# A change to a kernel

A Trainium2 kernel in raw Bass. Each change is traced through the code before it is run; then its result is given, and at the end why.

## The inputs

The reference program's inputs, by name, type and shape:

~~~text
x: float32 [32, 32, 512]
cond_128: float32 [32, 128]
fside_S_0: float32 [32]
L0_cond_weight: float32 [32, 8, 9]
L0_cond_c_weight: float32 [32, 128]
L0_ffn_w_gate: float32 [8, 170, 64]
L0_ffn_w_up: float32 [8, 170, 64]
L0_ffn_w_down: float32 [8, 64, 170]
L1_cond_W0: float32 [128, 128]
L1_cond_b0: float32 [128]
L1_cond_W1: float32 [128, 128]
L1_cond_b1: float32 [128]
L1_cond_W2: float32 [128, 8]
L1_cond_b2: float32 [8]
L1_cond_weight: float32 [8, 32, 32, 1]
L1_cond_bias_k: float32 [8, 32]
L1_ffn_gate_w: float32 [32, 512]
L1_ffn_expert_w: float32 [32, 512, 512]
L1_ffn_expert_b: float32 [32, 512]
~~~

## The kernel

This version passes the check below. Parts that the changes do not touch are left out, as marked.

~~~python
import concourse.bass as bass
from concourse import mybir
from contextlib import ExitStack
F32 = mybir.dt.float32
F32R = mybir.dt.float32r
BF16 = mybir.dt.bfloat16
I32 = mybir.dt.int32
U32 = mybir.dt.uint32
ALU = mybir.AluOpType
ACT = mybir.ActivationFunctionType
AX = mybir.AxisListType
P = 128
NB, CH, D = 32, 32, 512
TOK = NB * CH
NT = TOK // P
NPT = P // CH
R = D // P
TAPS = 9
QW = P + 2
OCT = 8
IN8, HID8, OUT8 = D // OCT, 170, D // OCT
OB = P // OCT
HC = -(-HID8 // OB)
HALF = TOK // 2
TPH = NT // 2
BW = HC * IN8
KC = 8
E = 32
DC = D // P
U = 8
NW = 2 * U
EARLY, MIDDLE = 3, 12
LAG = 5
XU = 2
G0 = E // U
PACE = 12
CHUNKS = TOK // P
XMAX = 16
PADROW = 1 << 20
C_ID, C_IO, C_MK, C_TRI, C_THR, C_ONE = 0, 128, 160, 164, 196, 204
CF_W = C_ONE + P
B_UP, B_ONE = 0, P
CB_W = 2 * P
GROUPS = {
    "nets": (("cond", NB), ("cwt", CH), ("w0", P), ("w1", P), ("w2", KC), ("b01", 2), ("rows", CH + KC)),
    "mix": (("perm", OCT * P // 2), ("wrep", CH * KC), ("bkr", KC)),
    "kept": (("cbf", CB_W // 2), ("gwt", DC * E), ("rec", NT * 2 * 4)),
}
NETS, MIX, KEPT = (sum(w for _, w in GROUPS[g]) for g in ("nets", "mix", "kept"))
def split(ap, group):
    out, at = [], 0
    for _, w in GROUPS[group]:
        out.append(ap[:, at:at + w])
        at += w
    return out
def build_adaln_ffn(nc, a):
    ctx = ExitStack()
    with ctx:
        def dram(name, shape, dt):
            return nc.dram_tensor(name, shape, dt, kind="Internal").ap()
# ... lines 61 to 64 left out
        def region(size):
            at = cur[0]
            cur[0] += -(-size // 32) * 32
            assert cur[0] <= nc.sbuf_usable_end, (cur[0], nc.sbuf_usable_end)
            return at
        def put(name, shape, dt, at):
            return nc.alloc_sbuf_tensor_at(name, shape, dt, offset=at)
        def own(name, shape, dt):
            n = 4 if dt != BF16 else 2
            for s in shape[1:]:
                n *= s
            return put(name, shape, dt, region(n))
        class Cursor:
            def __init__(self, at, size):
                self.at, self.end = at, at + size
            def put(self, name, shape, dt):
                n = 4 if dt != BF16 else 2
                for s in shape[1:]:
                    n *= s
                t = put(name, shape, dt, self.at)
                self.at += -(-n // 32) * 32
                assert self.at <= self.end, name
                return t
        MB = R * HC * P * 4
        YB = R * TOK * 4
# ... lines 90 to 100 left out
        acc = own("acc", [P, NT, D], F32)
        r_t = region(4 * D * 4)
        stmp = put("stmp", [P, 2, D], F32, r_t)
        htmp = put("htmp", [P, 2, D], F32, r_t + 2 * D * 4)
        combT = put("combT", [E, NT, P], F32, r_t)
        r_yr = region(2 * D * 4)
        yv = put("yv", [P, 2, D], F32, r_yr)
        yT = own("yT", [P, DC, P], F32)
        su = Cursor(r_h, 2 * HC * HALF * 4)
        xp = su.put("xp", [P, NB, QW], F32)
        base = su.put("base", [P, 3, BW], F32)
        wc = su.put("wc", [P, 3, P], F32)
        nets = su.put("nets", [P, NETS], F32)
        cb = su.put("cb", [P, NB, CH], F32)
        diag = su.put("diag", [NB, NB, CH], F32)
        sel = su.put("sel", [NB, NT, P], F32)
        cond, cwt, w0s, w1s, w2s, b01, rows = split(nets[:], "nets")
        h1, h2 = (su.put(n, [P, NB], F32) for n in ("h1", "h2"))
        asum = su.put("asum", [P, 3], F32)
        low = put("low", [P, BW], F32, r_t)
        sw = Cursor(r_w, EARLY * DC * D * 4)
        tern = sw.put("tern", [P, 3, BW], BF16)
        mix = sw.put("mix", [P, MIX], F32)
        perm, wrep, bkr = split(mix[:], "mix")
        perm = perm.bitcast(BF16).rearrange("p (k o) -> p k o", k=OCT)
        wrep = wrep.rearrange("p (o k) -> p o k", k=KC)
        prod = sw.put("prod", [P, CH, KC], F32)
        aggt = sw.put("aggt", [P, CH], F32)
        convt = put("convt", [P, 2, R, P], F32, r_yr)
        ex = Cursor(r_w, EARLY * DC * D * 4 + 2 * MB + 2 * YB + 2 * HC * HALF * 4 + HC * D * 4)
        wbuf = ex.put("wbuf", [P, NW, DC, D], F32)
        yg = [ex.put(f"yg{i}", [P, D], F32) for i in range(U)]
        xT = [ex.put(f"xT{i}", [P, DC, P], F32) for i in range(2)]
        res = [ex.put(f"res{i}", [P, D], F32) for i in range(U)]
        recs = ex.put("recs", [P, E + XU, 4], I32)
        cf = own("cf", [P, CF_W], F32)
# ... lines 137 to 149 left out
        aggb = own("aggb", [P, NT], F32)
        wsc = own("wsc", [P, 3], F32)
        thr = own("thr", [P, 3], F32)
        nthr = own("nthr", [P, 3], F32)
        sud = own("sud", [P, 1], F32)
        lg = own("lg", [P, E], F32)
        mx = own("mx", [P, 8], F32)
# ... lines 157 to 167 left out
        before = own("before", [E, XMAX], F32)
        lst = own("lst", [1, 2 * XMAX + 1 + XMAX], F32)
        todo = own("todo", [1, 2 * XMAX + 1], I32)
        bank = [ctx.enter_context(nc.psum_tensor(f"bank{i}", [P, 512], F32)) for i in range(8)]
        CONV = bank[0:2]
        CBB = bank[2:4]
        PG, PU = bank[2:4], bank[5:7]
        PD = (bank[4], bank[7])
        G, UU, DN = bank[0:2], bank[2:4], bank[5:7]
        BY, BT = bank[4], bank[7]
        EBB = (DN[0], G[1], UU[1], DN[1])
        XT, RS = bank[0:2], bank[2:4]
        def LG(j):
            return DN[0] if j == TPH - 1 else G[0]
        def PS(j):
            return DN[0] if j in (TPH - 2, TPH - 1) else UU[0]
        def sem(name):
            return ctx.enter_context(nc.semaphore(name))
        wc_in, cf_in, nets_in, mix_in, sel_in, kept_in, eb_in, base_in = (
            sem(s) for s in ("wc_in", "cf_in", "nets_in", "mix_in", "sel_in", "kept_in", "eb_in", "base_in"))
        XPG = (0, 1, 2, 4, 8)
        xp_in = [sem(f"xp_in{g}") for g in range(len(XPG) - 1)]
        acc_in = sem("acc_in")
        pads_in = sem("pads_in")
        w_in = [sem(f"w_in{u}") for u in range(U)]
        dve_chain, act_chain = sem("dve_chain"), sem("act_chain")
        ctx_mm, diag_done, cb_mm, cb_done = (sem(s) for s in ("ctx_mm", "diag_done", "cb_mm", "cb_done"))
        h1_mm, h1_done, h2_mm, h2_done = (sem(s) for s in ("h1_mm", "h1_done", "h2_mm", "h2_done"))
        att_mm, att_max, att_exp, att_done = (sem(s) for s in ("att_mm", "att_max", "att_exp", "att_done"))
        attx_mm, attx_done, mix_done = (sem(s) for s in ("attx_mm", "attx_done", "mix_done"))
        asum_done, scale_mm, tern_done = (sem(s) for s in ("asum_done", "scale_mm", "tern_done"))
        pg_mm, pg_done, pu_mm, pu_done, pd_mm, pd_done = (sem(s) for s in ("pg_mm", "pg_done", "pu_mm", "pu_done", "pd_mm", "pd_done"))
        conv_mm, convt_done, y0hi_done, y0lo_done = (sem(s) for s in ("conv_mm", "convt_done", "y0hi_done", "y0lo_done"))
        g_mm, u_mm, silu_done, h_done, hhi_done, hlo_done = (sem(s) for s in ("g_mm", "u_mm", "silu_done", "h_done", "hhi_done", "hlo_done"))
        d_mm, acc_done = sem("d_mm"), sem("acc_done")
        y_mm, y_done, yt_mm, yt_done, lg_mm = (sem(s) for s in ("y_mm", "y_done", "yt_mm", "yt_done", "lg_mm"))
        y_stored = [sem(f"y_stored{i}") for i in range(2)]
        gap_done, th_done, choice_done, pos_mm, slots_done, combt_done, eb_mm, acc2_done = (
            sem(s) for s in ("gap_done", "th_done", "choice_done", "pos_mm", "slots_done", "combt_done", "eb_mm", "acc2_done"))
        recs_out = sem("recs_out")
        combt_mm, amat_done = sem("combt_mm"), sem("amat_done")
        cnt_mm, more_done, incl_mm, before_done, list_mm, todo_done = (
            sem(s) for s in ("cnt_mm", "more_done", "incl_mm", "before_done", "list_mm", "todo_done"))
        recs_in, src_ready, dst_ready = sem("recs_in"), sem("src_ready"), sem("dst_ready")
        further_in = [sem(f"further_in{u}") for u in range(XU)]
        yg_in = [sem(f"yg_in{b}") for b in range(U)]
        res_out = sem("res_out")
        yg_zero, pool_steps, sp_steps = sem("yg_zero"), sem("pool_steps"), sem("sp_steps")
        xt_mm, xt_done, r_mm, res_done = (sem(s) for s in ("xt_mm", "xt_done", "r_mm", "res_done"))
        out_base = sem("out_base")
        ident = cf[:, C_ID:C_ID + P]
        iota = cf[:, C_IO:C_IO + E]
        bmask = cf[:, C_MK:C_MK + NPT]
        ones = cf[:, C_ONE:C_ONE + P]
        block = ctx.enter_context(nc.Block())
        TABLES = 2 * OCT
        BATCHES = [(g, b) for g in range(2, NT) for b in range(NPT)]
        def batches_by(i):
            return min(len(BATCHES), (i + 1) * len(BATCHES) // (TABLES - 1))
        CONV_BESIDE = {i // 2: BATCHES[batches_by(i) - 1][0] if BATCHES[batches_by(i) - 1][1] == NPT - 1 else BATCHES[batches_by(i) - 1][0] - 1
                       for i in range(TABLES) if batches_by(i) // NPT > batches_by(i - 1) // NPT}
        @block.sync
        def _(sp):
            sp.dma_start(wc[:], a["wc"]).then_inc(wc_in, 16)
            for n, (g0, g1) in enumerate(zip(XPG, XPG[1:])):
                sp.dma_start(xp[:, NPT * g0:NPT * g1], a["xp"][:, NPT * g0:NPT * g1]).then_inc(xp_in[n], 16)
                if n == 0:
                    sp.dma_start(base[:], a["base"]).then_inc(base_in, 16)
            sp.dma_start(sel[:], a["sel"]).then_inc(sel_in, 16)
            sp.dma_start(kept[:], a["kept"]).then_inc(kept_in, 16)
            sp.dma_start(eb[:], a["eb"]).then_inc(eb_in, 16)
            sp.dma_start(acc[:], a["x"].rearrange("(j p) d -> p j d", p=P)).then_inc(acc_in, 16)
            sp.dma_start(slots.rearrange("(c p e) w -> p c (e w)", p=P, e=E),
                         a["pads"].unsqueeze(1).to_broadcast([P, CHUNKS + 1, 4 * E])).then_inc(pads_in, 16)
            def load_w(e, b, u):
                for c in range(DC):
                    sp.dma_start(wbuf[:, bass.ds(b, 1), c], a["w"][bass.ds(e, 1), :, c].rearrange("a p d -> p a d")).then_inc(w_in[u], 16)
            sp.wait_ge(pd_mm, OCT)
            sp.wait_ge(mix_done, NT)
            for t in range(EARLY):
                load_w(t, t, t % U)
            def store_y(j):
                sp.wait_ge(y_done, j + 1)
                sp.dma_start(y_tab[P * j:P * (j + 1)], yv[:, j % 2]).then_inc(y_stored[j % 2], 16)
# ... lines 252 to 273 left out
            def load_further(e, c, u):
                sp.dma_start(recs[:, E + u], slots_v[bass.ds(c, 1), :, bass.ds(e, 1), :].rearrange("c p e w -> (c p) (e w)")).then_inc(further_in[u], 16)
# ... lines 276 to 305 left out
        def _(pool):
# ... lines 307 to 309 left out
            pool.wait_ge(pads_in, 16)
            pool.wait_ge(kept_in, 16)
            for j in range(NT):
                if j == NT - 2:
# ... lines 314 to 318 left out
                for k in range(2):
                    pool.indirect_dma_start(out=slots, out_offset=bass.IndirectOffsetOnAxis(ap=sid[:, j, k:k + 1], axis=0),
                                            in_=rec[:, j, k], in_offset=None).then_inc(recs_out, 16)
            for i in range(2):
                pool.wait_ge(y_stored[i], NT // 2 * 16)
            last_token, last_row = pool.to_reg(TOK - 1), pool.to_reg(TOK + P - 1)
            def gather(t, b):
                pool.wait_ge(src_ready, t + 1)
                pool.sem_inc(pool_steps, 1)
                pool.indirect_dma_start(out=yg[b][:], out_offset=None, in_=y_tab,
                                        in_offset=bass.IndirectOffsetOnAxis(ap=src[:, b:b + 1].bitcast(U32), axis=0),
                                        bounds_check=last_token, oob_is_err=False).then_inc(yg_in[b], 16)
            def scatter(t, b):
                pool.wait_ge(res_done, t + 1)
                if not (isinstance(t, int) and t == 0):
                    pool.wait_ge(res_out, t * 16)
                pool.sem_inc(pool_steps, 1)
                pool.indirect_dma_start(out=a["out"], out_offset=bass.IndirectOffsetOnAxis(ap=dst[:, b, 0:1].bitcast(U32), axis=0),
                                        in_=res[b][:], in_offset=None, compute_op=ALU.add,
                                        bounds_check=last_row).then_inc(res_out, 16)
            for t in range(U):
# ... lines 340 to 355 left out
            with pool.If(bodies > 0):
                with pool.Fori(1, bodies + 1) as g:
                    for u in range(XU):
                        gather(g * XU + (E + u), u)
                    for u in range(XU):
                        scatter(g * XU + (E + u), u)
        @block.scalar
        def _(act):
            chain = [0]
            def link(ins):
                chain[0] += 1
                ins.then_inc(act_chain, 1)
                act.wait_ge(act_chain, chain[0])
            act.dma_start(nets[:], a["nets"]).then_inc(nets_in, 16)
            act.dma_start(cf[:], a["cf"]).then_inc(cf_in, 16)
            act.dma_start(mix[:], a["mix"]).then_inc(mix_in, 16)
            act.wait_ge(base_in, 16)
            for m in range(3):
                if m:
                    act.wait_ge(asum_done, m)
                nc.scalar.activation(low[:], base[:, m], ACT.Abs, accum_out=asum[:, m:m + 1]).then_inc(asum_done, 1)
            for hm, bcol, h, hd in ((h1_mm, 0, h1, h1_done), (h2_mm, 1, h2, h2_done)):
                act.wait_ge(hm, 1)
                nc.scalar.activation(h[:], BY[:, NB * bcol:NB * (bcol + 1)], ACT.Gelu, bias=b01[:, bcol:bcol + 1]).then_inc(hd, 1)
                if bcol == 0:
                    act.wait_ge(cb_mm, 1)
                    for h_ in range(2):
                        nc.scalar.activation(cb[:].rearrange("p n c -> p (n c)")[:, 512 * h_:512 * (h_ + 1)], CBB[h_][:], ACT.Copy).then_inc(cb_done, 1)
            def conv_hi(g):
                act.wait_ge(convt_done, g + 1)
                nc.scalar.activation(y0hi[:, :, P * g:P * (g + 1)], convt[:, g % 2], ACT.Copy).then_inc(y0hi_done, 1)
            def gate_table(k):
                act.wait_ge(pg_mm, k + 1)
                for h_ in range(2):
                    v = nc.scalar.activation(mg[:, 2 * h_:2 * h_ + 2, :, OB * k:OB * (k + 1)],
                                             PG[h_][:, 0:BW // 2].rearrange("p (r c o) -> p r c o", r=2, o=OB), ACT.Copy)
                v.then_inc(pg_done, 1)
            def down_table(k):
                act.wait_ge(pd_mm, k + 1)
                for h_, (c0, c1) in enumerate(((0, 6), (6, HC))):
                    v = nc.scalar.activation(md[:, c0:c1, OUT8 * k:OUT8 * (k + 1)],
                                             PD[h_][:, 0:(c1 - c0) * OUT8].rearrange("p (c o) -> p c o", o=OUT8), ACT.Copy)
                v.then_inc(pd_done, 1)
            conv_hi(0)
            for g in range(NT):
# ... lines 401 to 405 left out
                if g == 1:
                    act.wait_ge(att_max, 1)
                    nc.scalar.activation(att[:], BY[0:NB, 64:64 + KC], ACT.Exp, bias=sm[:, 1:2], accum_out=sm[:, 2:3]).then_inc(att_exp, 1)
                if g == 4:
                    act.wait_ge(attx_mm, 1)
                    nc.scalar.activation(attx[:].rearrange("p g k -> p (g k)"), BT[:, 64:64 + NT * KC], ACT.Copy).then_inc(attx_done, 1)
            def silu(n):
                act.wait_ge(g_mm, n + 1)
                if n >= 2:
                    act.wait_ge(h_done, n - 1)
                nc.scalar.activation(stmp[:, n % 2], G[n % 2][:], ACT.Silu, scale=wsc[:, 0:1]).then_inc(silu_done, 1)
            def hid_hi(n):
                act.wait_ge(h_done, n + 1)
                nc.scalar.activation(hhi[:, n % HC], htmp[:, n % 2], ACT.Copy).then_inc(hhi_done, 1)
            def y_evac(j):
                act.wait_ge(y_mm, j + 1)
                if j == 0:
                    act.wait_ge(y0lo_done, NT)
                if j >= 2:
                    act.wait_ge(y_stored[j % 2], j // 2 * 16)
                    act.wait_ge(yt_mm, j - 1)
                nc.scalar.activation(yv[:, j % 2], BY[:], ACT.Identity, bias=aggb[:, j:j + 1]).then_inc(y_done, 1)
            def yt_evac(j):
                act.wait_ge(yt_mm, j + 1)
                if j >= 1:
                    act.wait_ge(lg_mm, j)
                nc.scalar.activation(yT[:].rearrange("p c t -> p (c t)"), BT[:], ACT.Copy).then_inc(yt_done, 1)
            def combt_evac(half):
                act.wait_ge(combt_mm, half + 1)
                if half == 0:
                    act.wait_ge(hlo_done, 2 * HC)
                nc.scalar.activation(combT[:, TPH * half:TPH * (half + 1)].rearrange("e j t -> e (j t)"),
                                     (G[1], BY)[half][0:E, :], ACT.Copy).then_inc(combt_done, 1)
            def weight_tanh(j):
                act.wait_ge(gap_done, j + 1)
                nc.scalar.activation(th, gap, ACT.Tanh, scale=0.5).then_inc(th_done, 1)
            act.wait_ge(tern_done, 3)
            for half in range(2):
                for c in range(HC):
                    n = half * HC + c
                    if half == 0 and 1 <= c <= OCT:
                        down_table(c - 1)
                    silu(n)
# ... lines 449 to 472 left out
            def evac(t, b):
                act.wait_ge(dst_ready, t + 1)
                act.wait_ge(r_mm, t + 1)
                nc.scalar.activation(res[b][:], RS[b % 2][:], ACT.Copy, scale=dst[:, b, 1:2].bitcast(F32)).then_inc(res_done, 1)
            for t in range(U):
                evac(t, t)
# ... lines 479 to 486 left out
                with act.Fori(1, bodies + 1) as g:
                    for u in range(XU):
                        evac(g * XU + (E + u), u)
        @block.vector
        def _(dve):
            chain = [0]
            def link(*results):
                for ins in results:
                    chain[0] += 1
                    ins.then_inc(dve_chain, 1)
                dve.wait_ge(dve_chain, chain[0])
            dve.wait_ge(cf_in, 16)
            dve.wait_ge(ctx_mm, 1)
            nc.vector.tensor_tensor(diag[:], BT[0:NB, 0:CH].unsqueeze(1).to_broadcast([NB, NB, CH]),
                                    ident[0:NB, 0:NB].unsqueeze(2).to_broadcast([NB, NB, CH]), ALU.mult).then_inc(diag_done, 1)
            dve.wait_ge(scale_mm, 1)
            nc.vector.tensor_scalar(wsc[:], BT[:, 32:35], 1.0 / (OCT * HID8 * IN8), None, ALU.mult).then_inc(dve_chain, 1)
            chain[0] += 1
            dve.wait_ge(dve_chain, chain[0])
            nc.vector.tensor_scalar(thr[:], wsc[:], 0.5, None, ALU.mult).then_inc(dve_chain, 1)
            nc.vector.tensor_scalar(nthr[:], wsc[:], -0.5, None, ALU.mult).then_inc(dve_chain, 1)
            nc.vector.tensor_tensor(sud[:], wsc[:, 1:2], wsc[:, 2:3], ALU.mult).then_inc(dve_chain, 1)
            chain[0] += 3
            dve.wait_ge(dve_chain, chain[0])
            def quantize(m):
                link(nc.vector.tensor_scalar(low[:], base[:, m], nthr[:, m:m + 1], None, ALU.is_lt))
                nc.vector.scalar_tensor_tensor(tern[:, m], base[:, m], thr[:, m:m + 1], low[:], ALU.is_gt, ALU.subtract).then_inc(tern_done, 1)
                dve.wait_ge(tern_done, m + 1)
            def conv_evac(g):
                dve.wait_ge(conv_mm, g + 1)
                if g == 0:
                    dve.wait_ge(cb_done, 2)
                if g >= 2:
                    dve.wait_ge(y0hi_done, g - 1)
                    dve.wait_ge(y0lo_done, g - 1)
                nc.vector.tensor_tensor(convt[:, g % 2].rearrange("p r (n c) -> p r n c", c=CH),
                                        CONV[g % 2][:].rearrange("p (n r c) -> p r n c", n=NPT, c=CH),
                                        cb[:, NPT * g:NPT * (g + 1)].unsqueeze(1).to_broadcast([P, R, NPT, CH]), ALU.add).then_inc(convt_done, 1)
            def up_table(k):
                dve.wait_ge(pu_mm, k + 1)
                for h_ in range(2):
                    v = nc.vector.tensor_copy(mu[:, 2 * h_:2 * h_ + 2, :, OB * k:OB * (k + 1)],
                                              PU[h_][:, 0:BW // 2].rearrange("p (r c o) -> p r c o", r=2, o=OB))
                v.then_inc(pu_done, 1)
            def mixed_kernel(t):
                link(nc.vector.tensor_tensor(prod[:], wrep, attx[:, t].unsqueeze(1).to_broadcast([P, CH, KC]), ALU.mult))
                link(nc.vector.tensor_reduce(aggt[:], prod[:], AX.X, ALU.add))
                nc.vector.tensor_tensor(bd[:, t].rearrange("p (b o) -> p b o", b=NPT),
                                        aggt[:].unsqueeze(1).to_broadcast([P, NPT, CH]),
                                        bmask.unsqueeze(2).to_broadcast([P, NPT, CH]), ALU.mult).then_inc(mix_done, 1)
                dve.wait_ge(mix_done, t + 1)
            quantize(0)
            conv_evac(0)
            quantize(1)
            conv_evac(1)
            for g in range(NT):
                up_table(g)
                if g in CONV_BESIDE:
                    conv_evac(CONV_BESIDE[g])
                if g == 0:
                    quantize(2)
                if g == 1:
                    dve.wait_ge(att_mm, 1)
                    link(nc.vector.reduce_max(sm[:, 0:1], BY[0:NB, 64:64 + KC], axis=AX.X))
                    nc.vector.tensor_scalar(sm[:, 1:2], sm[:, 0:1], -1.0, None, ALU.mult).then_inc(att_max, 1)
                if g == 2:
                    dve.wait_ge(att_exp, 1)
                    link(nc.vector.reciprocal(sm[:, 3:4], sm[:, 2:3]))
                    nc.vector.tensor_scalar(att[:], att[:], sm[:, 3:4], None, ALU.mult).then_inc(att_done, 1)
                if g == NT - 1:
                    dve.wait_ge(attx_done, 1)
                    dve.wait_ge(mix_in, 16)
                    link(nc.vector.tensor_tensor(prod[:, 0:NT, :], attx[:], bkr.unsqueeze(1).to_broadcast([P, NT, KC]), ALU.mult))
                    link(nc.vector.tensor_reduce(aggb[:], prod[:, 0:NT, :], AX.X, ALU.add))
            def hidden(n):
                dve.wait_ge(silu_done, n + 1)
                dve.wait_ge(u_mm, n + 1)
                if n >= 2:
                    dve.wait_ge(hhi_done, n - 1)
                    dve.wait_ge(hlo_done, n - 1)
                nc.vector.tensor_tensor(htmp[:, n % 2], UU[n % 2][:], stmp[:, n % 2], ALU.mult).then_inc(h_done, 1)
            def hid_lo(n):
                dve.wait_ge(hhi_done, n + 1)
                nc.vector.tensor_tensor(hlo[:, n % HC], htmp[:, n % 2], hhi[:, n % HC].bitcast(F32), ALU.subtract).then_inc(hlo_done, 1)
            def acc_evac(j):
                if j == 0:
                    dve.wait_ge(acc_in, 16)
                dve.wait_ge(d_mm, j + 1)
                nc.vector.scalar_tensor_tensor(acc[:, j], DN[j % 2][:], sud[:, 0:1], acc[:, j], ALU.mult, ALU.add).then_inc(acc_done, 1)
            def choose(j):
                dve.wait_ge(lg_mm, j + 1)
                link(nc.vector.max(mx[:], LG(j)[:, 0:E]))
                nc.vector.tensor_tensor(gap, mx[:, 0:1], mx[:, 1:2], ALU.subtract).then_inc(gap_done, 1)
                link(nc.vector.max_index(ix[:], mx[:], LG(j)[:, 0:E]))
                link(nc.vector.tensor_scalar(oh[:, 0], iota, ix[:, 0:1], None, ALU.is_equal),
                     nc.vector.tensor_scalar(oh[:, 1], iota, ix[:, 1:2], None, ALU.is_equal))
                nc.vector.tensor_tensor(amat[:, j], oh[:, 0], oh[:, 1], ALU.add).then_inc(amat_done, 1)
            def weigh(j):
                dve.wait_ge(th_done, j + 1)
                link(*(nc.vector.tensor_scalar(rec[:, j, k, 2:3].bitcast(F32), th, s, 0.5, ALU.mult, ALU.add) for k, s in ((0, 0.5), (1, -0.5))))
                link(nc.vector.tensor_scalar(comb[:, j], oh[:, 0], rec[:, j, 0, 2:3].bitcast(F32), None, ALU.mult))
                nc.vector.scalar_tensor_tensor(comb[:, j], oh[:, 1], rec[:, j, 1, 2:3].bitcast(F32), comb[:, j], ALU.mult, ALU.add).then_inc(choice_done, 1)
            def place(j):
                dve.wait_ge(pos_mm, j + 1)
                link(nc.vector.scalar_tensor_tensor(lg[:], PS(j)[:, E:2 * E], float(E), iota, ALU.mult, ALU.add))
                for k in range(2):
                    link(nc.vector.scalar_tensor_tensor(junk[:], iota, ix[:, k:k + 1], lg[:], ALU.is_equal, ALU.mult, accum_out=sidf[:, k:k + 1]))
                nc.vector.tensor_copy(sid[:, j], sidf[:]).then_inc(slots_done, 1)
                dve.wait_ge(slots_done, j + 1)
            def add_bias(j):
                dve.wait_ge(eb_mm, j + 1)
                nc.vector.tensor_tensor(acc[:, j], acc[:, j], EBB[j % TPH][:], ALU.add).then_inc(acc2_done, 1)
            dve.wait_ge(kept_in, 16)
            for half in range(2):
                for c in range(HC):
# ... lines 602 to 641 left out
            def xt_evac(i, u, first=False):
                dve.wait_ge(xt_mm, i + 1)
                if not first:
                    dve.wait_ge(r_mm, i - 1)
                nc.vector.tensor_copy(xT[u % 2][:].rearrange("p c t -> p (c t)"), XT[u % 2][:]).then_inc(xt_done, 1)
            def take_src(r, u):
                nc.vector.tensor_copy(src[:, u:u + 1], recs[:, bass.ds(r, 1), 0]).then_inc(src_ready, 1)
            def take_dst(r, u, scattered=None):
                if scattered is not None:
                    dve.wait_ge(res_out, scattered)
                nc.vector.tensor_copy(dst[:, u], recs[:, bass.ds(r, 1), 1:3].rearrange("p a w -> p (a w)")).then_inc(dst_ready, 1)
            xt_evac(0, 0, True)
            take_src(U, 0)
            xt_evac(1, 1, True)
            take_src(U + 1, 1)
            dve.wait_ge(cnt_mm, 1)
            link(nc.vector.tensor_copy(cnt, BY[0:E, 0:1]))
            nc.vector.tensor_scalar(junk[0:E, 0:8], cf[0:E, C_THR:C_THR + 8], cnt, 0.0, ALU.is_lt, ALU.add, accum_out=more[:]).then_inc(more_done, 1)
            dve.wait_ge(incl_mm, 1)
            link(nc.vector.tensor_copy(incl, BY[0:E, 0:1]))
            nc.vector.tensor_scalar(before[:], iota[0:E, 0:XMAX], incl, None, ALU.is_ge).then_inc(before_done, 1)
            dve.wait_ge(list_mm, 1)
            ends = lst[:, 2 * XMAX + 1:]
            link(nc.vector.tensor_copy(lst[:, 0:2 * XMAX + 1], BY[0:1, 0:2 * XMAX + 1]))
            link(nc.vector.tensor_scalar(ends, lst[:, 0:XMAX], float(E), None, ALU.is_ge))
            link(nc.vector.tensor_tensor(lst[:, 0:XMAX], lst[:, 0:XMAX], ends, ALU.subtract))
            link(nc.vector.scalar_tensor_tensor(lst[:, XMAX:2 * XMAX], iota[0:1, 0:XMAX], 1.0, lst[:, XMAX:2 * XMAX], ALU.add, ALU.subtract))
            link(nc.vector.scalar_tensor_tensor(junk[0:1, 0:XMAX], ends, float(CHUNKS), lst[:, XMAX:2 * XMAX], ALU.mult, ALU.max))
            link(nc.vector.tensor_copy(lst[:, XMAX:2 * XMAX], junk[0:1, 0:XMAX]))
            link(nc.vector.tensor_scalar(junk[0:1, 0:XMAX // XU - 1], cf[0:1, C_IO + XU:C_IO + XMAX:XU], lst[:, 2 * XMAX:2 * XMAX + 1], 0.0, ALU.is_lt, ALU.add,
                                         accum_out=lg[0:1, 0:1]))
            nc.vector.tensor_copy(todo[:, 2 * XMAX:2 * XMAX + 1], lg[0:1, 0:1]).then_inc(dve_chain, 1)
            chain[0] += 1
            link(nc.vector.tensor_copy(todo[:, 0:2 * XMAX], lst[:, 0:2 * XMAX]))
            nc.vector.engine_nop().then_inc(todo_done, 1)
            for t in range(2, U):
# ... lines 678 to 701 left out
        def _(pe):
            mm = nc.tensor.matmul
            def conv(g, b):
                if b == 0 and g in XPG:
                    pe.wait_ge(xp_in[XPG.index(g)], 16)
                if b == 0 and g >= 2:
                    pe.wait_ge(convt_done, g - 1)
                for s in range(3):
                    v = mm(CONV[g % 2][:, P * b:P * (b + 1)], xp[:, NPT * g + b, s:s + P], wc[:, s], start=(s == 0), stop=(s == 2))
                if b == NPT - 1:
                    v.then_inc(conv_mm, 1)
            def table(k, m, banks, made, used):
                if k >= 1:
                    pe.wait_ge(used, k)
                cut = BW // 2 if m < 2 else 6 * OUT8
                for h_, (c0, c1) in enumerate(((0, cut), (cut, BW))):
                    v = mm(banks[h_][:, 0:c1 - c0], perm[:, k], tern[:, m, c0:c1], start=True, stop=True)
                v.then_inc(made, 1)
            pe.wait_ge(wc_in, 16)
            for b in range(NPT):
                conv(0, b)
            pe.wait_ge(nets_in, 16)
            pe.wait_ge(cf_in, 16)
            mm(BT[0:NB, 0:CH], cond, cwt, start=True, stop=False)
            mm(BT[0:NB, 0:CH], ones[0:1, 0:NB], rows[0:1, 0:CH], start=False, stop=True).then_inc(ctx_mm, 1)
            mm(BY[:, 0:NB], w0s, cond, start=True, stop=True).then_inc(h1_mm, 1)
            for b in range(NPT):
                conv(1, b)
            pe.wait_ge(diag_done, 1)
            pe.wait_ge(asum_done, 3)
            mm(BT[:, 32:35], ones, asum[:], start=True, stop=True).then_inc(scale_mm, 1)
            for h_ in range(2):
                v = mm(CBB[h_][:], ones[0:NB, :], diag[:].rearrange("b n c -> b (n c)")[:, 512 * h_:512 * (h_ + 1)], start=True, stop=True)
            v.then_inc(cb_mm, 1)
            pe.wait_ge(h1_done, 1)
            mm(BY[:, NB:2 * NB], w1s, h1[:], start=True, stop=True).then_inc(h2_mm, 1)
            pe.wait_ge(cb_done, 2)
            pe.wait_ge(mix_in, 16)
            for g in range(OCT):
                for m, banks, made, used in ((0, PG, pg_mm, pg_done), (1, PU, pu_mm, pu_done)):
                    if g == 0:
                        pe.wait_ge(tern_done, m + 1)
                    table(g, m, banks, made, used)
                    for tile, b in BATCHES[batches_by(2 * g + m - 1):batches_by(2 * g + m)]:
                        conv(tile, b)
                if g == 0:
                    pe.wait_ge(h2_done, 1)
                    mm(BY[0:NB, 64:64 + KC], h2[:], w2s, start=True, stop=False)
                    mm(BY[0:NB, 64:64 + KC], ones[0:1, 0:NB], rows[0:1, CH:CH + KC], start=False, stop=True).then_inc(att_mm, 1)
                if g == 3:
                    pe.wait_ge(sel_in, 16)
                    pe.wait_ge(att_done, 1)
                    for t in range(NT):
                        v = mm(BT[:, 64 + KC * t:64 + KC * (t + 1)], sel[:, t], att[:], start=True, stop=True)
                    v.then_inc(attx_mm, 1)
            pe.wait_ge(convt_done, NT)
            pe.wait_ge(pg_done, OCT)
            pe.wait_ge(pu_done, OCT)
            def hidden(n, half):
                c = n % HC
# ... lines 762 to 764 left out
                for banks, tab, used, made in ((G, mg, silu_done, g_mm), (UU, mu, h_done, u_mm)):
                    if n >= 2:
                        pe.wait_ge(used, n - 1)
                    for r in range(R):
                        for part, y in enumerate((y0hi, y0lo)):
                            v = mm(banks[n % 2][:], tab[:, r, c], y[:, r, HALF * half:HALF * (half + 1)],
                                   start=(r == 0 and part == 0), stop=(r == R - 1 and part == 1))
                    v.then_inc(made, 1)
            def y(j):
                pe.wait_ge(acc_done, j + 1)
                if j >= 1:
                    pe.wait_ge(y_done, j)
                mm(BY[:], bd[:, j], acc[:, j], start=True, stop=True).then_inc(y_mm, 1)
            def yt(j):
                pe.wait_ge(y_done, j + 1)
                if j >= 1:
                    pe.wait_ge(yt_done, j)
                for c in range(DC):
                    v = nc.tensor.transpose(BT[:, P * c:P * (c + 1)], yv[:, j % 2, P * c:P * (c + 1)], ident)
                v.then_inc(yt_mm, 1)
            def logits(j):
                pe.wait_ge(yt_done, j + 1)
                if j >= 1:
                    pe.wait_ge(amat_done, j)
                if j == TPH - 1:
                    pe.wait_ge(slots_done, j)
                for c in range(DC):
                    v = mm(LG(j)[:, 0:E], yT[:, c], gwt[:, c], start=(c == 0), stop=(c == DC - 1))
                v.then_inc(lg_mm, 1)
            def positions(j):
                pe.wait_ge(amat_done, j + 1)
                if j >= 1:
                    pe.wait_ge(slots_done, j)
                for t in range(j):
                    mm(PS(j)[:, E:2 * E], cbf[:, B_ONE:B_ONE + P], amat[:, t], start=(t == 0), stop=False)
                mm(PS(j)[:, E:2 * E], cbf[:, B_UP:B_UP + P], amat[:, j], start=(j == 0), stop=True).then_inc(pos_mm, 1)
            def bias(j):
                if j >= TPH:
                    pe.wait_ge(acc2_done, j - TPH + 1)
                mm(EBB[j % TPH][:], combT[:, j], eb[:], start=True, stop=True).then_inc(eb_mm, 1)
            L = TPH - 1
            beside_hidden = {0: (y, L), 1: (positions, L - 1), 2: (yt, L), 4: (logits, L), 7: (positions, L)}
            def beside_down(j):
                t = j % TPH
                return {**({1: (y, j - 1), 4: (yt, j - 1), 8: (logits, j - 1)} if t >= 1 else {}),
                        **({6: (positions, j - 2)} if t >= 2 else {})}
            def weights_across(half):
                pe.wait_ge(choice_done, (half + 1) * TPH)
                if half == 1:
                    pe.wait_ge(y_done, NT)
                for t in range(TPH):
                    v = nc.tensor.transpose((G[1], BY)[half][0:E, P * t:P * (t + 1)], comb[:, TPH * half + t], ident)
                v.then_inc(combt_mm, 1)
            def down(j):
# ... lines 819 to 826 left out
                for c in range(HC):
# ... lines 828 to 830 left out
                    for part, h in enumerate((hhi, hlo)):
                        v = mm(DN[j % 2][:], h[:, c, P * t:P * (t + 1)], md[:, c], start=(c == 0 and part == 0), stop=(c == HC - 1 and part == 1))
                    if c == HC - 1:
                        v.then_inc(d_mm, 1)
# ... lines 835 to 837 left out
            for half in range(2):
                for c in range(HC):
                    if half == 1 and c == 1:
                        pe.wait_ge(amat_done, TPH - 1)
                    hidden(half * HC + c, half)
                    if half == 0 and c < OCT:
                        if c == 0:
                            pe.wait_ge(attx_done, 1)
                            pe.wait_ge(tern_done, 3)
                        table(c, 2, PD, pd_mm, pd_done)
                    if half == 1 and c in beside_hidden:
                        step, tile = beside_hidden[c]
                        step(tile)
                pe.wait_ge(pd_done, OCT)
                for t in range(TPH):
                    down(half * TPH + t)
            y(NT - 1)
            pe.wait_ge(eb_in, 16)
            pe.wait_ge(combt_done, 1)
            bias(0)
            yt(NT - 1)
            positions(NT - 2)
            logits(NT - 1)
            for j in range(1, TPH):
                bias(j)
            positions(NT - 1)
            weights_across(1)
            pe.wait_ge(combt_done, 2)
            for j in range(TPH, NT):
                bias(j)
            def transposes(t, n, b, first=False):
                pe.wait_ge(yg_in[b], n * 16)
                if not first:
                    pe.wait_ge(xt_done, t - 1)
                for c in range(DC):
                    v = nc.tensor.transpose(XT[b % 2][:, P * c:P * (c + 1)], yg[b][:, P * c:P * (c + 1)], ident)
                v.then_inc(xt_mm, 1)
            def product(t, n, b, u, first=False):
                pe.wait_ge(xt_done, t + 1)
                pe.wait_ge(w_in[u], n * 64)
                if not first:
                    pe.wait_ge(res_done, t - 1)
                for c in range(DC):
                    v = mm(RS[u % 2][:], xT[u % 2][:, c], wbuf[:, bass.ds(b, 1), c].rearrange("p a d -> p (a d)"), start=(c == 0), stop=(c == DC - 1))
                v.then_inc(r_mm, 1)
            transposes(0, 1, 0, True)
            pe.wait_ge(acc2_done, NT)
            for j in range(NT):
                v = mm(BY[0:E, 0:1], amat[:, j], cbf[:, B_ONE:B_ONE + 1], start=(j == 0), stop=(j == NT - 1))
            v.then_inc(cnt_mm, 1)
            transposes(1, 1, 1, True)
            product(0, 1, 0, 0, True)
            pe.wait_ge(more_done, 1)
            mm(BY[0:E, 0:1], cf[0:E, C_TRI:C_TRI + E], more[:], start=True, stop=True).then_inc(incl_mm, 1)
            pe.wait_ge(before_done, 1)
            mm(BY[0:1, 0:XMAX], ones[0:E, 0:1], before[:], start=True, stop=True)
            mm(BY[0:1, XMAX:2 * XMAX], more[:], before[:], start=True, stop=True)
            mm(BY[0:1, 2 * XMAX:2 * XMAX + 1], more[:], ones[0:E, 0:1], start=True, stop=True).then_inc(list_mm, 1)
            for t in range(2, U):
                transposes(t, 1, t)
# ... lines 898 to 919 left out
def layouts(i):
# ... lines 921 to 940 left out
    def hidden_pad(w, axis):
        shape = list(w.shape)
        shape[axis] = HC * OB
        p = np.zeros(shape, f)
        p[tuple(slice(0, n) for n in w.shape)] = w
        return p
    base = np.zeros((P, 3, BW), f)
# ... lines 948 to 958 left out
    o["wrep"] = np.tile(i["L1_cond_weight"][..., 0].transpose(2, 1, 0), (NPT, 1, 1))
    o["bkr"] = np.tile(i["L1_cond_bias_k"].T, (NPT, 1))
# ... lines 961 to 963 left out
    def bf16_bits(v):
        return (np.ascontiguousarray(v).view(np.uint32) >> 16).astype(np.uint16).reshape(P, -1).view(f)
# ... lines 966 to 969 left out
    S = np.zeros((OCT, OCT, OCT), f)
    S[0, 0, 0] = 1
    for n in range(1, OCT):
        S[0, n, n] = S[n, 0, n] = 1
        S[n, n, 0] = -1
# ... lines 975 to 1008 left out
def kernel(**inputs):
    import numpy as np
    import concourse.bacc as bacc
    from concourse.bass_utils import run_bass_kernel_spmd
    arrays = layouts({k: np.asarray(v) for k, v in inputs.items()})
    nc = bacc.Bacc("TRN2", target_bir_lowering=False, num_devices=1)
    a = {k: nc.dram_tensor(f"in_{k}", v.shape, mybir.dt.from_np(v.dtype), kind="ExternalInput").ap() for k, v in arrays.items()}
    a["out"] = nc.dram_tensor("out", (TOK + P, D), F32, kind="ExternalOutput").ap()
    build_adaln_ffn(nc, a)
    r = run_bass_kernel_spmd(nc, [{f"in_{k}": v for k, v in arrays.items()}], core_ids=[0])
    return r.results[0]["out"][0:TOK].reshape(NB, CH, D)
~~~

## The check

Each version is built for the chip and then run in the instruction-level simulator with its race detector on. The run must end, and the outputs must be finite and agree with the reference within bounds. A version can fail by a data race, a semaphore race, a deadlock, NaN or inf, wrong values, a read of memory that it has not written, or a refusal by the build. The simulator fills memory that was never written with NaN and refuses most reads of bytes that still belong to an earlier tile. The race detector takes semaphore waits and drains, with what follows from them, as order. Queue order serves between TensorE's matmuls and transposes, except in the row-tile case below; on another engine it does not order a compute instruction's write after an earlier compute instruction's read, whatever the distance. It also counts as data races, when nothing orders them, two engines on one PSUM bank and 32-partition quadrant, reads included; two matmuls from different row tiles of one tiling mode into one bank and quadrant; and two Pool instructions in which different Q7 cores both read or both write the same 16 partitions, the cores being counted from each operand's start partition. A wait on an engine's compute instruction covers its earlier compute instructions. Most reads of SBUF or PSUM bytes last written under another tensor's name are refused, padding included.

## Change 1, to the kernel above

~~~diff
--- before.py
+++ after.py
@@ -183,8 +183,9 @@
             return DN[0] if j in (TPH - 2, TPH - 1) else UU[0]
         def sem(name):
             return ctx.enter_context(nc.semaphore(name))
-        wc_in, cf_in, nets_in, mix_in, sel_in, kept_in, eb_in, base_in = (
-            sem(s) for s in ("wc_in", "cf_in", "nets_in", "mix_in", "sel_in", "kept_in", "eb_in", "base_in"))
+        wc_in, cf_in, nets_in, mix_in, sel_in, kept_in, eb_in = (
+            sem(s) for s in ("wc_in", "cf_in", "nets_in", "mix_in", "sel_in", "kept_in", "eb_in"))
+        base_in = [sem(f"base_in{m}") for m in range(3)]
         XPG = (0, 1, 2, 4, 8)
         xp_in = [sem(f"xp_in{g}") for g in range(len(XPG) - 1)]
         acc_in = sem("acc_in")
@@ -195,7 +196,7 @@
         h1_mm, h1_done, h2_mm, h2_done = (sem(s) for s in ("h1_mm", "h1_done", "h2_mm", "h2_done"))
         att_mm, att_max, att_exp, att_done = (sem(s) for s in ("att_mm", "att_max", "att_exp", "att_done"))
         attx_mm, attx_done, mix_done = (sem(s) for s in ("attx_mm", "attx_done", "mix_done"))
-        asum_done, scale_mm, tern_done = (sem(s) for s in ("asum_done", "scale_mm", "tern_done"))
+        asum_done, scale_mm, thr_done, tern_done = (sem(s) for s in ("asum_done", "scale_mm", "thr_done", "tern_done"))
         pg_mm, pg_done, pu_mm, pu_done, pd_mm, pd_done = (sem(s) for s in ("pg_mm", "pg_done", "pu_mm", "pu_done", "pd_mm", "pd_done"))
         conv_mm, convt_done, y0hi_done, y0lo_done = (sem(s) for s in ("conv_mm", "convt_done", "y0hi_done", "y0lo_done"))
         g_mm, u_mm, silu_done, h_done, hhi_done, hlo_done = (sem(s) for s in ("g_mm", "u_mm", "silu_done", "h_done", "hhi_done", "hlo_done"))
@@ -232,7 +233,9 @@
             for n, (g0, g1) in enumerate(zip(XPG, XPG[1:])):
                 sp.dma_start(xp[:, NPT * g0:NPT * g1], a["xp"][:, NPT * g0:NPT * g1]).then_inc(xp_in[n], 16)
                 if n == 0:
-                    sp.dma_start(base[:], a["base"]).then_inc(base_in, 16)
+                    for m in range(3):
+                        sp.dma_start(base[:, m], a["base"][:, m]).then_inc(base_in[m], 16)
+                    sp.dma_start(mix[:], a["mix"]).then_inc(mix_in, 16)
             sp.dma_start(sel[:], a["sel"]).then_inc(sel_in, 16)
             sp.dma_start(kept[:], a["kept"]).then_inc(kept_in, 16)
             sp.dma_start(eb[:], a["eb"]).then_inc(eb_in, 16)
@@ -368,9 +371,8 @@
                 act.wait_ge(act_chain, chain[0])
             act.dma_start(nets[:], a["nets"]).then_inc(nets_in, 16)
             act.dma_start(cf[:], a["cf"]).then_inc(cf_in, 16)
-            act.dma_start(mix[:], a["mix"]).then_inc(mix_in, 16)
-            act.wait_ge(base_in, 16)
             for m in range(3):
+                act.wait_ge(base_in[m], 16)
                 if m:
                     act.wait_ge(asum_done, m)
                 nc.scalar.activation(low[:], base[:, m], ACT.Abs, accum_out=asum[:, m:m + 1]).then_inc(asum_done, 1)
@@ -499,15 +501,12 @@
             dve.wait_ge(ctx_mm, 1)
             nc.vector.tensor_tensor(diag[:], BT[0:NB, 0:CH].unsqueeze(1).to_broadcast([NB, NB, CH]),
                                     ident[0:NB, 0:NB].unsqueeze(2).to_broadcast([NB, NB, CH]), ALU.mult).then_inc(diag_done, 1)
-            dve.wait_ge(scale_mm, 1)
-            nc.vector.tensor_scalar(wsc[:], BT[:, 32:35], 1.0 / (OCT * HID8 * IN8), None, ALU.mult).then_inc(dve_chain, 1)
-            chain[0] += 1
-            dve.wait_ge(dve_chain, chain[0])
-            nc.vector.tensor_scalar(thr[:], wsc[:], 0.5, None, ALU.mult).then_inc(dve_chain, 1)
-            nc.vector.tensor_scalar(nthr[:], wsc[:], -0.5, None, ALU.mult).then_inc(dve_chain, 1)
-            nc.vector.tensor_tensor(sud[:], wsc[:, 1:2], wsc[:, 2:3], ALU.mult).then_inc(dve_chain, 1)
-            chain[0] += 3
-            dve.wait_ge(dve_chain, chain[0])
+            def scales(m0, m1):
+                dve.wait_ge(scale_mm, min(m0 + 1, 2))
+                link(nc.vector.tensor_scalar(wsc[:, m0:m1], BT[:, 32 + m0:32 + m1], 1.0 / (OCT * HID8 * IN8), None, ALU.mult))
+                nc.vector.engine_nop().then_inc(thr_done, 1)
+                link(nc.vector.tensor_scalar(thr[:, m0:m1], wsc[:, m0:m1], 0.5, None, ALU.mult),
+                     nc.vector.tensor_scalar(nthr[:, m0:m1], wsc[:, m0:m1], -0.5, None, ALU.mult))
             def quantize(m):
                 link(nc.vector.tensor_scalar(low[:], base[:, m], nthr[:, m:m + 1], None, ALU.is_lt))
                 nc.vector.scalar_tensor_tensor(tern[:, m], base[:, m], thr[:, m:m + 1], low[:], ALU.is_gt, ALU.subtract).then_inc(tern_done, 1)
@@ -535,8 +534,12 @@
                                         aggt[:].unsqueeze(1).to_broadcast([P, NPT, CH]),
                                         bmask.unsqueeze(2).to_broadcast([P, NPT, CH]), ALU.mult).then_inc(mix_done, 1)
                 dve.wait_ge(mix_done, t + 1)
+            scales(0, 1)
             quantize(0)
             conv_evac(0)
+            scales(1, 3)
+            nc.vector.tensor_tensor(sud[:], wsc[:, 1:2], wsc[:, 2:3], ALU.mult).then_inc(dve_chain, 1)
+            chain[0] += 1
             quantize(1)
             conv_evac(1)
             for g in range(NT):
@@ -718,21 +721,26 @@
                     v = mm(banks[h_][:, 0:c1 - c0], perm[:, k], tern[:, m, c0:c1], start=True, stop=True)
                 v.then_inc(made, 1)
             pe.wait_ge(wc_in, 16)
-            for b in range(NPT):
-                conv(0, b)
+            conv(0, 0)
             pe.wait_ge(nets_in, 16)
             pe.wait_ge(cf_in, 16)
             mm(BT[0:NB, 0:CH], cond, cwt, start=True, stop=False)
             mm(BT[0:NB, 0:CH], ones[0:1, 0:NB], rows[0:1, 0:CH], start=False, stop=True).then_inc(ctx_mm, 1)
             mm(BY[:, 0:NB], w0s, cond, start=True, stop=True).then_inc(h1_mm, 1)
-            for b in range(NPT):
-                conv(1, b)
+            for b in range(1, NPT):
+                conv(0, b)
+            def scale(m0, m1):
+                pe.wait_ge(asum_done, m1)
+                mm(BT[:, 32 + m0:32 + m1], ones, asum[:, m0:m1], start=True, stop=True).then_inc(scale_mm, 1)
             pe.wait_ge(diag_done, 1)
-            pe.wait_ge(asum_done, 3)
-            mm(BT[:, 32:35], ones, asum[:], start=True, stop=True).then_inc(scale_mm, 1)
+            scale(0, 1)
             for h_ in range(2):
                 v = mm(CBB[h_][:], ones[0:NB, :], diag[:].rearrange("b n c -> b (n c)")[:, 512 * h_:512 * (h_ + 1)], start=True, stop=True)
             v.then_inc(cb_mm, 1)
+            for b in range(NPT):
+                conv(1, b)
+            pe.wait_ge(thr_done, 1)
+            scale(1, 3)
             pe.wait_ge(h1_done, 1)
             mm(BY[:, NB:2 * NB], w1s, h1[:], start=True, stop=True).then_inc(h2_mm, 1)
             pe.wait_ge(cb_done, 2)
@@ -858,9 +866,10 @@
             yt(NT - 1)
             positions(NT - 2)
             logits(NT - 1)
-            for j in range(1, TPH):
+            bias(1)
+            positions(NT - 1)
+            for j in range(2, TPH):
                 bias(j)
-            positions(NT - 1)
             weights_across(1)
             pe.wait_ge(combt_done, 2)
             for j in range(TPH, NT):
~~~

### Trace

1. The hunks, in order.
- Semaphores: `base_in` becomes three semaphores, and `thr_done` is added.
- SP: the single load of `base` becomes three loads of `base[:, m]`, and the `mix` load moves here from ACT.
- ACT: it drops its `mix` load, and its `base_in` wait moves inside the loop that writes `low` and `asum`.
- DVE: the block computing `wsc`, `thr`, `nthr`, `sud` becomes `scales(m0, m1)`. It reads BT (bank 7) columns 32 to 34.
- DVE calls: `scales(0, 1)` before `quantize(0)`, then `scales(1, 3)` and `sud` before `quantize(1)`.
- PE: conv(0, 1..3) moves behind the context products, conv(1, *) moves behind the CBB products, and the scale matmul splits into `scale(0, 1)` and `scale(1, 3)`.
- PE tail: `positions(NT - 1)` now comes before bias(2) and bias(3).

2. Loads. Each `base[:, m]` is [128, 704] fp32, because HC = 11 and BW = 11 * 64. The three destinations are disjoint, and each has its own semaphore reaching 16. `act.wait_ge(base_in[m], 16)` therefore means that slice has landed, as the Trainium skill's DMA page asks of the full count. The DVE reads `base[:, 0]` only after scale_mm 1, behind asum_done 1, behind base_in[0]. That closes the reads of `base`.

3. Does `mix` keep its guards? It still has one increment of 16 on `mix_in`. PE waits `pe.wait_ge(mix_in, 16)` before the tables, and DVE waits on it before using `bkr`. The destination lies after `tern` in the `sw` cursor, so it is disjoint from `tern`. The later `load_w` over that region sits behind `pd_mm` and `mix_done`. Both DMAs touching the region are ordered by those waits.

4. PE order at the front. conv(0, 0) writes bank 0 columns 0 to 127. The context products write bank 7 (BT) and bank 4 (BY), then conv(0, 1..3) fills the rest of bank 0. `conv_mm` is incremented only at b = 3, so conv_evac(0) sees the whole tile. Each b has its own start and finishes before the next begins in that bank, so clearing the bits loses nothing. conv(1, *) uses bank 1, which has no reader yet. The CBB products write banks 2 and 3, with the ACT copies behind `cb_mm`.

5. BT handoff. PE waits `diag_done` before `scale(0, 1)` writes BT column 32, so the DVE read of BT for `diag` is over. The DVE reads column 32 after scale_mm 1. `link` waits for that instruction, then the `engine_nop` raises `thr_done` to 1. PE waits for thr_done 1 before `scale(1, 3)` writes columns 33 and 34 of the same bank. The second DVE read waits scale_mm min(2, 2) = 2. The later BT writes at column 64 wait `att_done`, which follows the second read on the DVE with its chain waits. Bank 7 is closed.

6. Could `thr_done` be met by different increments? The first call gives 1. The second gives 2 only after scale_mm 2, which follows PE's wait for 1. Only one increment can meet the wait. Chain counts: scales(0, 1) adds 1 and then 2, and the same again for (1, 3). `sud` adds 1 without a wait, and the next `link` in quantize(1) waits for a total that includes it. No stale scalar is read: `thr` and `nthr` are linked before quantize.

7. Could the front deadlock? ACT's three Abs passes need only loads and asum_done. PE reaches scale(0, 1) after diag_done and asum_done 1. DVE runs quantize(0), then conv_evac(0) needs conv_mm 1 and cb_done 2. ACT supplies cb_done after h1_mm 1 and cb_mm 1, both issued by PE before thr_done is awaited. DVE has raised thr_done already, so PE issues scale(1, 3) after asum_done 3. No cycle.

8. `asum`. PE reads column 0 for scale(0, 1) while ACT may be writing column 1 or 2. Those are different bytes. The second product reads columns 1 and 2 after asum_done 3. No overlap remains.

9. `low` is the output of every Abs pass: `nc.scalar.activation(low[:], base[:, m], ACT.Abs, accum_out=...)`. It is also DVE scratch: `link(nc.vector.tensor_scalar(low[:], base[:, m], nthr[:, m:m + 1], ...))`. Both name the single tensor at r_t, 2816 bytes per partition. What orders ACT passes m = 1 and m = 2 against quantize(0)?

10. Before the change, DVE's one wait for scale_mm 1 stood behind PE's `pe.wait_ge(asum_done, 3)`, so all three ACT writes were over. After it, PE waits `pe.wait_ge(asum_done, m1)` with m1 = 1. DVE's waits up to quantize(0) are cf_in, ctx_mm 1, scale_mm 1 and its own chain. PE's earlier waits are wc_in, xp_in[0], nets_in, cf_in and diag_done. None of them implies asum_done 2 or 3.

11. The opposite direction: ACT passes 1 and 2 wait `base_in[m]` and `asum_done` m, and nothing from DVE. So ACT's write of `low` in pass 1 or 2 and DVE's write in quantize(0) are unordered. So are those ACT writes and DVE's read of `low` in `scalar_tensor_tensor(tern[:, 0], ...)`. conv_evac(0) comes after quantize(0), so its cb_done wait, which would cover all Abs passes, arrives too late. If pass 1 lands between the two DVE instructions, `tern[:, 0]` subtracts absolute values instead of flags.

12. quantize(1) sits behind scale_mm 2 and asum_done 3, so only quantize(0) is exposed.

13. Tail. PS(7) is UU[0], bank 2. bias(1) uses bank 1, bias(2) bank 3 and bias(3) bank 6, so the banks do not clash. positions(7) waits amat_done 8 and slots_done 7. Whether DVE reaches place(6) and choose(7) before an add_bias of 2 or 3 is in left-out lines, so a cycle there can be neither shown nor excluded.

14. Weighing. The unordered pair on `low` needs no unseen line, since every wait between the two engines up to `quantize(0)` is printed, and it is met early in the run. A tail deadlock would come later and stays unproven. Wrong values would only follow from the same overlap. The forecast is a data race on `low` between ACT's Abs passes 1 and 2 and DVE's quantize(0).

Verdict before the run: it fails with a data race (chance of passing: 3 in 100).

### Result

The version failed with a data race.

~~~text
RaceCondition: Single-core race (core 0)
WRITE(low_72) without proper synchronization with prior op WRITE(low_72) which is Activation instruction #5, but this WRITE is only synchronized with Activation instructions through #3.
Prior Instruction I-1275 : ACT Activation wait:S[asum_done]>=2 out=[dt.float32@low_72_set:[[704, 128], [1, 704]], dt.float32@asum_71_set+2:[[3, 128], [1, 1]]] in=[dt.float32@base_63_set+1408:[[2112, 128], [1, 704]], 0, 1, 0] func=ActivationFunctionType.Abs  update:S[asum_done]++1
Current Instruction I-1658 : DVE TensorScalarPtr wait:S[dve_chain]>=3 out=[dt.float32@low_72_set:[[704, 128], [1, 704]]] in=[dt.float32@base_63_set:[[2112, 128], [1, 704]], dt.float32@nthr_111_set:[[3, 128], [1, 1]]] op0=AluOpType.is_lt reverse0=False op1=AluOpType.bypass reverse1=False apply_transpose=False is_tensor_scalar_addr=False is_scalar_tensor_tensor=False is_tensor_tensor_scan=False negate_second_output=False  update:S[dve_chain]++1
~~~

## Trying a fix

Steps 9 to 11 found this fault: ACT instruction #5 is the Abs pass m = 2 (wait asum_done 2) writing low_72, while the DVE's is_lt into low_72 is synchronized only through #3. quantize needs flag bytes of its own; waiting for asum_done 3 would undo the early start.

~~~diff
--- before.py
+++ after.py
@@ -119,4 +119,5 @@
         asum = su.put("asum", [P, 3], F32)
         low = put("low", [P, BW], F32, r_t)
+        qlow = put("qlow", [P, BW], F32, r_t + 2 * D * 4)
         sw = Cursor(r_w, EARLY * DC * D * 4)
         tern = sw.put("tern", [P, 3, BW], BF16)
@@ -509,6 +510,6 @@
                      nc.vector.tensor_scalar(nthr[:, m0:m1], wsc[:, m0:m1], -0.5, None, ALU.mult))
             def quantize(m):
-                link(nc.vector.tensor_scalar(low[:], base[:, m], nthr[:, m:m + 1], None, ALU.is_lt))
-                nc.vector.scalar_tensor_tensor(tern[:, m], base[:, m], thr[:, m:m + 1], low[:], ALU.is_gt, ALU.subtract).then_inc(tern_done, 1)
+                link(nc.vector.tensor_scalar(qlow[:], base[:, m], nthr[:, m:m + 1], None, ALU.is_lt))
+                nc.vector.scalar_tensor_tensor(tern[:, m], base[:, m], thr[:, m:m + 1], qlow[:], ALU.is_gt, ALU.subtract).then_inc(tern_done, 1)
                 dve.wait_ge(tern_done, m + 1)
             def conv_evac(g):
~~~

ACT alone now writes low, and the DVE alone uses qlow. The 2816 bytes of qlow fit the 4096 of htmp and start past the end of low, so no region grows. The DVE waits for tern_done 3 before hidden(0) writes htmp, so the reuse is ordered; combT comes later still. The main risk is the tail: positions(NT - 1) ahead of bias(2) could deadlock if left-out DVE lines run add_bias(2) before choose(7). Chance of passing: 82 in 100.

The patched version passed the check.

The run confirms that `qlow` parts the two writers, and that this program ends with agreeing values; it was not run on a chip. The patch cures the fault with no added wait, so `quantize(0)` may still overlap Abs passes 1 and 2. Its price is a second use of the first 2816 bytes of `htmp`. The tail deadlock named as the main risk of the patch rested on left-out lines; it did not occur.

## Why change 1 failed

A wait covers an engine's instructions only up to the one waited for; the message and the waits in the code both show it. Before the change, `pe.wait_ge(asum_done, 3)` ahead of the scale product put all three Abs passes before `quantize(0)`.

A chip would be exposed as well: the Trainium skill's architecture overview calls unsynchronised concurrent access to the same memory a real hazard. `asum` comes from the accumulator and is unaffected.

The trace in hindsight. Steps 9 to 11 decided it, and the reported pair is among those in step 11. Step 13 left a tail deadlock open because the DVE order stood in left-out lines. The patched version keeps that tail order, with `positions(NT - 1)` ahead of bias(2), and passed, so the simulator met no deadlock there.

To carry over. When one wait for a whole series of passes is split so that a consumer starts after the first, list every buffer that the later passes still read or write, including the discarded main output of an accumulating activation. Where the consumer writes one of them, or reads one that those passes write, or from another engine touches their PSUM bank and 32-partition quadrant, reads included, give it other bytes (in PSUM another bank or quadrant) or have another wait order the two.
